# A change to a kernel

A Trainium2 kernel in raw Bass. Each change is traced through the code before it is run; then its result is given, and at the end why.

## The inputs

The reference program's inputs, by name, type and shape:

~~~text
L0_attn_X: float32 [2, 1024, 128]
L0_attn_Wq: float32 [128, 128]
L0_attn_Wv: float32 [128, 128]
L0_attn_q_norm_w: float32 [16, 8]
L0_attn_v_norm_w: float32 [16, 8]
L0_ffn_Wqkv: float32 [6, 128, 3072]
L0_ffn_q_scale: float32 [6, 64]
L0_ffn_k_scale: float32 [6, 64]
L0_ffn_Wo: float32 [6, 1024, 128]
L0_ffn_ln_g: float32 [6, 128]
L0_ffn_ln_b: float32 [6, 128]
L0_ffn_W1: float32 [6, 128, 682]
L0_ffn_b1: float32 [6, 682]
L0_ffn_W2: float32 [6, 341, 128]
L0_ffn_b2: float32 [6, 128]
~~~

## The kernel

This version passes the check below. Parts that the changes do not touch are left out, as marked.

~~~python
from contextlib import ExitStack
import concourse.bass as bass
from concourse import mybir
ALU = mybir.AluOpType
ACT = mybir.ActivationFunctionType
AX = mybir.AxisListType
F32 = mybir.dt.float32
P = 128
LAYERS = 6
BATCH, SEQ = 2, 1024
BPB = SEQ // P
NB = BATCH * BPB
STEPS = LAYERS * NB
HEADS, DH = 16, 64
INNER = HEADS * DH
FT = INNER // P
WIN = 32
NW = P // WIN
FF = 341
FFT = [(0, 128), (128, 128), (256, FF - 256)]
LH, LD = 16, 8
MASKED = -4e37
SCORE_SCALE = 8.0
def bcast(ap, axis, count):
    wide = ap.unsqueeze(axis)
    shape = list(wide.shape)
    shape[axis] = count
    return wide.broadcast_to(shape)
def build(nc, x_in, wqv_in, lin_w_in, wqkv_in, scales_in, wo_in, w1_in, b1_in, w2_in, cols_in,
          square_in, head_in, window_in, rope_in, out):
    with ExitStack() as ctx:
        def sb(name, shape, stack=ctx):
            return stack.enter_context(nc.sbuf_tensor(name, shape, F32))
        def sem(name, stack=ctx):
            return stack.enter_context(nc.semaphore(name))
        x1 = sb("x1", [P, NB, P])
        xT = sb("xT", [P, NB * P])
        square = sb("square", [P, 4, P])
        eps = sb("eps", [P, 2])
        ident, mean_w, causal, head_blocks = (square[:, k, :] for k in range(4))
# ... lines 41 to 44 left out
class Norm:
    def __init__(self, nc, ctx, tag, eps):
        self.eps = eps
        def sb(name, shape):
            return ctx.enter_context(nc.sbuf_tensor(f"{tag}_{name}", shape, F32))
        def sem(name):
            return ctx.enter_context(nc.semaphore(f"{tag}_{name}"))
        self.sq, self.mean, self.var = sb("sq", [P, NB, P]), sb("mean", [P, NB]), sb("var", [P, NB])
        self.std, self.rstd = sb("std", [P, NB]), sb("rstd", [P, NB])
        self.summed, self.meaned, self.centered = sem("summed"), sem("meaned"), sem("centered")
        self.squared, self.varsum, self.rooted = sem("squared"), sem("varsum"), sem("rooted")
        self.inverted, self.done = sem("inverted"), sem("done")
    def vector(self, dve, k, src, dst):
        dve.tensor_reduce(self.mean[:, :], src, AX.X, ALU.add).then_inc(self.summed, 1)
        dve.wait_ge(self.summed, k)
        dve.tensor_scalar(self.mean[:, :], self.mean[:, :], 1.0 / P, None, ALU.mult).then_inc(self.meaned, 1)
        dve.wait_ge(self.meaned, k)
        dve.tensor_tensor(dst, src, bcast(self.mean[:, :], 2, P), ALU.subtract).then_inc(self.centered, 1)
        dve.wait_ge(self.squared, k)
        dve.tensor_reduce(self.var[:, :], self.sq[:, :, :], AX.X, ALU.add).then_inc(self.varsum, 1)
        dve.wait_ge(self.rooted, k)
        dve.reciprocal(self.rstd[:, :], self.std[:, :]).then_inc(self.inverted, 1)
        dve.wait_ge(self.inverted, k)
        dve.tensor_tensor(dst, dst, bcast(self.rstd[:, :], 2, P), ALU.mult).then_inc(self.done, 1)
    def scalar(self, act, k, dst):
        act.wait_ge(self.centered, k)
        act.activation(self.sq[:, :, :], dst, ACT.Square).then_inc(self.squared, 1)
        act.wait_ge(self.varsum, k)
        act.activation(self.std[:, :], self.var[:, :], ACT.Sqrt, scale=1.0 / P, bias=self.eps)\
           .then_inc(self.rooted, 1)
def linear_attention(nc, outer, x_in, wqv_in, lin_w_in, square_in, head_in, x1, xT, square, eps):
    ident, _, causal, head_blocks = (square[:, k, :] for k in range(4))
    HALF = NB // 2
    NH2 = 2 * LH
    with ExitStack() as ctx:
        def sb(name, shape):
            return ctx.enter_context(nc.sbuf_tensor(name, shape, F32))
        def sem(name):
            return ctx.enter_context(nc.semaphore(name))
# ... lines 84 to 103 left out
        ps = ctx.enter_context(nc.psum_tensor("ps_lin", [P, 4096], F32))
# ... lines 105 to 121 left out
        def _(sp):
            sp.dma_start(x[:, :, :], x_in.rearrange("(n p) d -> p n d", p=P)).then_inc(x_loaded, 16)
            sp.dma_start(square[:, :, :], square_in).then_inc(c_loaded, 16)
            sp.dma_start(head_of[:, :], head_in).then_inc(c_loaded, 16)
            sp.dma_start(wqv[:, :], wqv_in).then_inc(w_loaded, 16)
            sp.dma_start(lin_w[:, :], lin_w_in.partition_broadcast(P)).then_inc(w_loaded, 16)
# ... lines 128 to 147 left out
            def score(n, u):
                pe.wait_ge(staged, n + 1)
                pe.wait_ge(heads_cut, n + 1)
                for g in range(4):
                    last = pe.matmul(psa[:, g * 512:(g + 1) * 512], k_feat[:, u, :],
                                     q_heads[:, u, 4 * g:4 * g + 4, :], start=True, stop=True)
                last.then_inc(scored, 1)
# ... lines 155 to 166 left out
            def pair(i, last=False):
                for u in range(2):
                    pe.wait_ge(causal_cut, i + u + 1)
                    if last and u:
                        pe.wait_ge(out_copied, NB - 1)
                    else:
                        score(i + u + 1, 1 - u)
                    outputs(i + u, u)
# ... lines 175 to 196 left out
            def stage(n, u):
                act.activation(k_feat[:, u, :], xnT[:, bass.ds(n * P, P)], ACT.Copy)
                act.activation(q_feat[:, u, :], qT[:, bass.ds(n * P, P)], ACT.Copy)
                act.activation(k_tok[:, u, :], xn[:, bass.ds(n, 1), :].rearrange("p a d -> p (a d)"), ACT.Copy)\
                   .then_inc(staged, 1)
# ... lines 202 to 222 left out
        def _(dve):
            dve.wait_ge(x_loaded, 16)
            norm.vector(dve, 1, x[:, :, :], xn[:, :, :])
            for g, src in enumerate((psb, psa)):
                dve.wait_ge(qv_squared, g + 1)
                dve.tensor_reduce(qvss[:, :], qvsq[:, :, :].rearrange("p n (h d) -> p (n h) d", d=LD),
                                  AX.X, ALU.add).then_inc(qv_summed, 1)
                dve.wait_ge(qv_rooted, g + 1)
                dve.reciprocal(qvr[:, :], qvstd[:, :]).then_inc(qv_inverted, 1)
# ... lines 232 to 236 left out
            def cut_heads(n, u):
                src = qT[:, bass.ds(n * P, P)]
                dve.tensor_tensor(q_heads[:, u, :, :], bcast(src, 1, LH), bcast(head_of[:, :], 2, P),
                                  ALU.mult).then_inc(heads_cut, 1)
            dve.wait_ge(qsT_copied, 1)
            cut_heads(0, 0)
            def step(n, u, last=False):
                if not last:
                    cut_heads(n + 1, 1 - u)
                dve.wait_ge(scored, n + 1)
                dve.tensor_tensor(scores[:, u, :, :], psa.rearrange("p (h q) -> p h q", h=LH),
                                  bcast(causal, 1, LH), ALU.mult).then_inc(causal_cut, 1)
                dve.wait_ge(state_done, n + 1)
                dve.tensor_tensor(delta[:, :], ps_state, head_blocks, ALU.mult).then_inc(delta_cut, 1)
                dve.wait_ge(delta_cut, n + 1)
# ... lines 252 to 267 left out
            dve.wait_ge(norm.done, 2)
            dve.tensor_tensor(x1[:, :, :], x[:, :, :], o[:, :, :], ALU.add).then_inc(x1_summed, 1)
            dve.wait_ge(x1_summed, 1)
            norm.vector(dve, 3, x1[:, :, :], o[:, :, :])
        @block.gpsimd
        def _(pool):
            pool.memset(eps[:, 0:1], 1e-5).then_inc(eps_set, 1)
            pool.memset(eps[:, 1:2], 1e-8).then_inc(eps_set, 1)
            pool.wait_ge(w_loaded, 32)
            for g in range(2):
                pool.wait_ge(qv_scaled, g + 1)
                part = qv[:, g * HALF:(g + 1) * HALF, :]
                pool.tensor_tensor(part, part, bcast(lin_w[:, :], 1, HALF), ALU.mult).then_inc(qv_weighted, 1)
def layers(nc, outer, wqkv_in, scales_in, wo_in, w1_in, b1_in, w2_in, cols_in, window_in, rope_in,
           xT, ident, mean_w, eps):
    with ExitStack() as ctx:
        def sb(name, shape):
            return ctx.enter_context(nc.sbuf_tensor(name, shape, F32))
        def sem(name):
            return ctx.enter_context(nc.semaphore(name))
        def psum(name):
            return ctx.enter_context(nc.psum_tensor(name, [P, 1024], F32))
# ... lines 290 to 305 left out
        rot = sb("rot", [P, 2, 2, HEADS, 2, DH // 2])
# ... lines 307 to 309 left out
        vtok = sb("vtok", [P, 2, 2, FT, DH])
        vwin = sb("vwin", [P, NW, 2, FT, DH])
# ... lines 312 to 316 left out
        pT = sb("pT", [P, FT, P])
        attn = sb("attn", [P, HEADS, DH])
        attnT = sb("attnT", [P, FT, P])
        xp = sb("xp", [P, 2, P])
        xs2 = sb("xs2", [P, P + 1])
        carry2 = sb("carry2", [P, BPB + 1])
        xc = sb("xc", [P, P])
        xcsq = sb("xcsq", [P, P])
        std = sb("std", [P, P])
# ... lines 326 to 328 left out
        gate = sb("gate", [P, 3, P])
        hid = sb("hid", [P, 3, P])
        r0, r1, r2, pm = psum("r0"), psum("r1"), psum("r2"), psum("pm")
        names = (
# ... lines 333 to 338 left out
            "masked maxed summed inverted normed residual1 shifted2 carried2 centered rstd_ready hatted "
            "xn2_ready gated x_ready "
            "cleared_pool max_taken q_added q_scaled k_added k_scaled"
        ).split()
        S = {name: sem(name) for name in names}
        block = ctx.enter_context(nc.Block())
        def runs(n):
            return not isinstance(n, int) or 0 <= n < STEPS
        def slots(u):
            return (r0, r1, r2) if u == 0 else (r0, r2, r1)
        def run(eng, step):
            for n in range(-2, 2):
                step(n, n % 2)
            with eng.Fori(1, STEPS // 2 - 1) as j:
                step(2 * j, 0)
                step(2 * j + 1, 1)
            for n in range(STEPS - 2, STEPS + 2):
                step(n, n % 2)
        def slot(n):
            return xT[:, bass.ds((n % NB) * P, P)]
        @block.sync
        def _(sp):
            sp.dma_start(window[:, :, :], window_in).then_inc(S["tables_loaded"], 16)
            sp.dma_start(rope[:, :, :, :], rope_in).then_inc(S["tables_loaded"], 16)
            sp.dma_start(scales[:, :, :, :], scales_in.partition_broadcast(P)).then_inc(S["tables_loaded"], 16)
            sp.dma_start(cols[:, :, :], cols_in).then_inc(S["tables_loaded"], 16)
            for t, (at, rows) in enumerate(FFT):
                sp.dma_start(b1[0:rows, t, :], b1_in[at:at + rows, :]).then_inc(S["tables_loaded"], 16)
            def load_wqkv(layer):
                sp.dma_start(wqkv[:, bass.ds(layer % 2, 1), :], wqkv_in[bass.ds(layer, 1), :, :]
                             .rearrange("a p n -> p a n")).then_inc(S["wqkv_loaded"], 16)
            def load_wo(layer):
                sp.dma_start(wo[:, :, :], wo_in[bass.ds(layer, 1), :, :]
                             .rearrange("a (f p) n -> p (a f) n", p=P)).then_inc(S["wo_loaded"], 16)
            def load_w1(layer):
                sp.dma_start(w1[:, :], w1_in[bass.ds(layer, 1), :, :].rearrange("a p n -> p (a n)"))\
                  .then_inc(S["w1_loaded"], 16)
            def load_w2(layer):
                for t, (at, rows) in enumerate(FFT):
                    sp.dma_start(w2[0:rows, t, :], w2_in[bass.ds(layer, 1), at:at + rows, :]
                                 .rearrange("a p n -> p (a n)")).then_inc(S["w2_loaded"], 16)
            def spread_v(n, u):
                turn = n + 1 if isinstance(n, int) else sp.snap(n + 1)
                sp.wait_ge(S["v_copied"], turn)
                sp.wait_ge(S["vwin_free"], turn)
                for s in range(2):
                    for w in range(NW):
                        own = vtok[WIN * w:WIN * (w + 1), u, s, :, :]
                        before = vtok[WIN * (w - 1):WIN * w, u, s, :, :] if w else vtok[P - WIN:P, 1 - u, s, :, :]
                        for c, src in enumerate((before, own)):
                            at = DH * s + WIN * c
                            sp.dma_start(vwin[at:at + WIN, w, s, :, :], src).then_inc(S["v_spread"], 16)
            load_wqkv(0)
            load_wo(0)
            load_w1(0)
            load_w2(0)
            sp.wait_ge(S["cleared_pool"], 3)
            spread_v(0, 0)
            spread_v(1, 1)
            with sp.Fori(0, LAYERS - 1) as layer:
                sp.wait_ge(S["v_proj"], NB * layer + 1)
                load_wqkv(layer + 1)
                with sp.Fori(1, NB // 2) as j:
                    spread_v(layer * NB + 2 * j, 0)
                    spread_v(layer * NB + 2 * j + 1, 1)
                used = sp.snap(NB * (layer + 1))
                spread_v(used, 0)
                sp.wait_ge(S["wo_done"], used)
                load_wo(layer + 1)
                spread_v(used + 1, 1)
                sp.wait_ge(S["up_done"], used)
                load_w1(layer + 1)
                sp.wait_ge(S["down_done"], used)
                load_w2(layer + 1)
            with sp.Fori((STEPS - NB) // 2 + 1, STEPS // 2) as j:
                spread_v(2 * j, 0)
                spread_v(2 * j + 1, 1)
        @block.tensor
        def _(pe):
            def project(n, u, k, dst, done):
                pe.wait_ge(S["staged1"], n + 1)
                pe.wait_ge(S["wqkv_loaded"], 16 * (n // NB + 1))
                for c in range(2):
                    w = wqkv[:, bass.ds((n // NB) % 2, 1), k * INNER + c * 512:k * INNER + (c + 1) * 512]
                    last = pe.matmul(dst[:, c * 512:(c + 1) * 512], xs1[:, u, 0:P],
                                     w.rearrange("p a n -> p (a n)"), start=True, stop=True)
                last.then_inc(S[done], 1)
            def transpose_all(dst, src, done):
                for f in range(FT):
                    last = pe.transpose(dst[:, f * P:(f + 1) * P], src[:, f * P:(f + 1) * P], ident)
                last.then_inc(S[done], 1)
            def score(n, u, dst):
                pe.wait_ge(S["qT_copied"], n + 1)
                pe.wait_ge(S["kT_copied"], n + 1)
                for f in range(FT):
                    for w in range(NW):
                        rows = slice(WIN * w, WIN * (w + 1))
                        last = pe.matmul(dst[rows, f * P:(f + 1) * P], qT[:, f, rows],
                                         kT[:, u, f, :, WIN * w:WIN * (w + 2)], start=True, stop=True)
                last.then_inc(S["scores_done"], 1)
            def attend(n, dst):
                pe.wait_ge(S["pT_copied"], n + 1)
                pe.wait_ge(S["v_spread"], 16 * 4 * NW * (n + 1))
                for f in range(FT):
                    for w in range(NW):
                        rows = slice(WIN * w, WIN * (w + 1))
                        last = pe.matmul(dst[rows, f * P:(f + 1) * P], pT[:, f, rows], vwin[:, w, :, f, :],
                                         start=True, stop=True)
                last.then_inc(S["vwin_free"], 1)
            def out_project(n):
                pe.wait_ge(S["attnT_copied"], n + 1)
                pe.wait_ge(S["wo_loaded"], 16 * (n // NB + 1))
                for f in range(FT):
                    last = pe.matmul(pm[:, 512:512 + P], wo[:, f, :], attnT[:, f, :], start=(f == 0),
                                     stop=(f == FT - 1))
                last.then_inc(S["wo_done"], 1)
            def ff_mean(n):
                pe.wait_ge(S["shifted2"], n + 1)
                if not (isinstance(n, int) and n == 0):
                    pe.wait_ge(S["x_ready"], NB + n)
                pe.matmul(pm[:, 0:P], mean_w, xs2[:, 0:P], start=True, stop=True).then_inc(S["mean_done"], 1)
            def ff_var(n):
                pe.wait_ge(S["xc_squared"], n + 1)
                pe.matmul(pm[:, 0:P], mean_w, xcsq[:, :], start=True, stop=True)\
                  .then_inc(S["var_done"], 1)
            def ff_up(n):
                pe.wait_ge(S["xn2_ready"], n + 1)
                if runs(n + 1):
                    pe.wait_ge(S["residual1"], n + 2)
                pe.wait_ge(S["w1_loaded"], 16 * (n // NB + 1))
                for half in range(2):
                    for t, (at, rows) in enumerate(FFT):
                        last = pe.matmul(pm[0:rows, 512 * half + t * P:512 * half + (t + 1) * P],
                                         w1[:, half * FF + at:half * FF + at + rows], xn2[:, :],
                                         start=True, stop=True)
                last.then_inc(S["up_done"], 1)
            def ff_down(n):
                pe.wait_ge(S["gated"], 3 * (n + 1))
                pe.wait_ge(S["w2_loaded"], 48 * (n // NB + 1))
                for t, (at, rows) in enumerate(FFT):
                    last = pe.matmul(pm[:, 0:P], w2[0:rows, t, :], hid[0:rows, t, :], start=(t == 0),
                                     stop=(t == 2))
                last.then_inc(S["down_done"], 1)
            def step(n, u):
                a, b, c = slots(u)
                if runs(n):
                    if isinstance(n, int) and n == 0:
                        pe.wait_ge(S["k_turned"], 3 * 2)
                    score(n, u, c)
                if runs(n - 2):
                    ff_up(n - 2)
                if runs(n + 2):
                    if isinstance(n, int) and n == -1:
                        pe.wait_ge(S["q_turned"], 3)
                    project(n + 2, u, 0, a, "q_proj")
                    project(n + 2, u, 1, b, "k_proj")
                if runs(n + 1):
                    if runs(n):
                        pe.wait_ge(S["masked"], n + 1)
                    else:
                        pe.wait_ge(S["k_turned"], 3)
                    project(n + 1, 1 - u, 2, c, "v_proj")
                if runs(n):
                    pe.wait_ge(S["exped"], n + 1)
                    if runs(n + 2):
                        pe.wait_ge(S["q_turned"], 3 * (n + 3))
                    transpose_all(a, probs[:, :, :].rearrange("p h k -> p (h k)"), "pT_done")
                if runs(n + 1):
                    pe.wait_ge(S["q_scaled"], n + 2)
                    pe.wait_ge(S["v_copied"], n + 2)
                    transpose_all(c, rot[:, 1 - u, 0, :, :, :].rearrange("p h a d -> p (h a d)"), "qT_done")
                if runs(n):
                    if runs(n + 2):
                        pe.wait_ge(S["k_turned"], 3 * (n + 3))
                    attend(n, b)
                if runs(n - 2):
                    ff_down(n - 2)
                if runs(n + 1):
                    if not runs(n):
                        pe.wait_ge(S["q_turned"], 3 * 2)
                    pe.wait_ge(S["k_scaled"], n + 2)
                    transpose_all(a, rot[:, 1 - u, 1, :, :, :].rearrange("p h a d -> p (h a d)"), "kT_done")
                if runs(n - 1):
                    ff_mean(n - 1)
                if runs(n):
                    pe.wait_ge(S["normed"], n + 1)
                    if runs(n + 1):
                        pe.wait_ge(S["qT_copied"], n + 2)
                    transpose_all(c, attn[:, :, :].rearrange("p h d -> p (h d)"), "attnT_done")
                if runs(n - 1):
                    ff_var(n - 1)
                if runs(n):
                    out_project(n)
            run(pe, step)
        @block.scalar
        def _(act):
            def stage(n, u):
                act.wait_ge(S["x_ready"], n + 1)
                if not (isinstance(n, int) and n == 0):
                    act.wait_ge(S["carried1"], n)
                x = slot(n)
                act.activation(xs1[0:64, u, 0:P], x[0:64, :], ACT.Copy)
                act.activation(xs1[64:P, u, 1:P + 1], x[64:P, :], ACT.Copy)
                act.activation(xs1[64:P, u, 0:1], carry1[64:P, bass.ds(n % BPB, 1)], ACT.Copy)\
                   .then_inc(S["staged1"], 1)
                act.activation(carry1[64:P, bass.ds(n % BPB + 1, 1)],
                               xT[64:P, bass.ds((n % NB) * P + P - 1, 1)], ACT.Copy).then_inc(S["carried1"], 1)
            def copy_k(n, u, src):
                act.wait_ge(S["kT_done"], n + 1)
                src = src[:, :].rearrange("p (f t) -> p f t", f=FT)
                for s in range(2):
                    rows = slice(64 * s, 64 * s + 64)
                    act.activation(kT[rows, 1 - u, :, s, 0:WIN], src[rows, :, P - WIN:P], ACT.Copy)
                    last = act.activation(kT[rows, u, :, s, WIN:WIN + P], src[rows, :, :], ACT.Copy)
                last.then_inc(S["kT_copied"], 1)
            def square(n, k, src, proj, done):
                act.wait_ge(S[proj], n + 1)
                act.activation(squares[:, k, :], src[:, :], ACT.Square).then_inc(S[done], 1)
            def copy_v(n, u, src):
                act.wait_ge(S["v_proj"], n + 1)
                if not (isinstance(n, int) and n == 0):
                    act.wait_ge(S["v_spread"], 16 * 4 * NW * n)
                act.activation(vtok[:, u, :, :, :].rearrange("p s f d -> p f s d"),
                               src[:, :].rearrange("p (f s d) -> p f s d", f=FT, s=2), ACT.Copy)\
                   .then_inc(S["v_copied"], 1)
            def root_qk(n):
                act.wait_ge(S["q_summed"], n + 1)
                act.wait_ge(S["k_summed"], n + 1)
                act.activation(norms[:, :, :], ss[:, :, :], ACT.Sqrt).then_inc(S["qk_rooted"], 1)
            def root_var(n):
                act.wait_ge(S["var_done"], n + 1)
                act.activation(std[:, :], pm[:, 0:P], ACT.Sqrt, bias=eps[:, 0:1]).then_inc(S["std_rooted"], 1)
            def exp(n):
                act.wait_ge(S["max_taken"], n + 1)
                act.activation(probs[:, :, :], sm[:, :, :], ACT.Exp, scale=SCORE_SCALE)\
                   .then_inc(S["exped"], 1)
            def copy_out(src, dst, waits, done, n):
                act.wait_ge(S[waits], n + 1)
                act.activation(dst[:, :, :].rearrange("p f t -> p (f t)"), src[:, :], ACT.Copy)\
                   .then_inc(S[done], 1)
            def ff_square(n):
                act.wait_ge(S["centered"], n + 1)
                act.activation(xcsq[:, :], xc[:, :], ACT.Square).then_inc(S["xc_squared"], 1)
            def ff_gelu(n):
                act.wait_ge(S["up_done"], n + 1)
                for t, (at, rows) in enumerate(FFT):
                    last = act.activation(gate[0:rows, t, :], pm[0:rows, 512 + t * P:512 + (t + 1) * P],
                                          ACT.Gelu, bias=b1[0:rows, t, bass.ds(2 * (n // NB) + 1, 1)])
                last.then_inc(S["gelued"], 1)
            def step(n, u):
                a, b, c = slots(u)
                if runs(n + 1):
                    root_qk(n + 1)
                if runs(n - 2):
                    root_var(n - 2)
                if runs(n + 2):
                    square(n + 2, 0, a, "q_proj", "q_squared")
                    square(n + 2, 1, b, "k_proj", "k_squared")
                if runs(n):
                    exp(n)
                if runs(n + 1):
                    copy_v(n + 1, 1 - u, c)
                if runs(n):
                    copy_out(a, pT, "pT_done", "pT_copied", n)
                if runs(n + 1):
                    copy_out(c, qT, "qT_done", "qT_copied", n + 1)
                if runs(n - 2):
                    ff_gelu(n - 2)
                if runs(n + 1):
                    copy_k(n + 1, 1 - u, a)
                if runs(n + 3):
                    stage(n + 3, 1 - u)
                if runs(n - 1):
                    ff_square(n - 1)
                if runs(n):
                    copy_out(c, attnT, "attnT_done", "attnT_copied", n)
            act.wait_ge(S["tables_loaded"], 7 * 16)
# ... lines 616 to 620 left out
        def _(dve):
            def tables(entry, layer, parity):
                dve.tensor_tensor(table[:, bass.ds(parity * BPB + entry, 1), :, :]
                                  .rearrange("p a k d -> p (a k d)"),
                                  rope[:, bass.ds(entry, 1), :, :].rearrange("p a k d -> p (a k d)"),
                                  scales[:, bass.ds(layer, 1), :, :].rearrange("p a k d -> p (a k d)"),
                                  ALU.mult).then_inc(S["tabled"], 1)
            def turn(n, u, k, src, squared, turned, added):
                dve.wait_ge(S[squared], n + 1)
                if not (isinstance(n, int) and n == 0):
                    dve.wait_ge(S[added], n)
                entry = ((n // NB) % 2) * BPB + n % BPB
                cos = table[:, bass.ds(entry, 1), 2 * k, :].rearrange("p a d -> p (a d)")
                v = src[:, :].rearrange("p (h a d) -> p h a d", h=HEADS, a=2)
                dve.tensor_tensor(rot[:, u, k, :, :, :].rearrange("p h a d -> p h (a d)"),
                                  src[:, :].rearrange("p (h d) -> p h d", h=HEADS),
                                  bcast(cos, 1, HEADS), ALU.mult).then_inc(S[turned], 1)
                for a in range(2):
                    sin = table[:, bass.ds(entry, 1), 2 * k + 1, 32 * a:32 * a + 32]\
                        .rearrange("p a d -> p (a d)")
                    dve.tensor_tensor(rot_sin[:, k, :, a, :], v[:, :, 1 - a, :], bcast(sin, 1, HEADS),
                                      ALU.mult).then_inc(S[turned], 1)
            def norm_square(k, summed):
                dve.tensor_reduce(ss[:, k, :], squares[:, k, :].rearrange("p (h d) -> p h d", h=HEADS),
                                  AX.X, ALU.add).then_inc(S[summed], 1)
            def invert_norms(n):
                dve.wait_ge(S["qk_rooted"], n + 1)
                dve.tensor_scalar(norms[:, :, :], norms[:, :, :], 1e-12, None, ALU.max)\
                   .then_inc(S["floored"], 1)
                dve.wait_ge(S["floored"], n + 1)
                dve.reciprocal(rnorm[:, :, :], norms[:, :, :]).then_inc(S["rnorm_ready"], 1)
            def mask(n, u, src):
                dve.wait_ge(S["scores_done"], n + 1)
                m = window[:, bass.ds((n // 2) % 4, 1), :].rearrange("p a k -> p (a k)") if u == 0 \
                    else window[:, 1, :]
                dve.tensor_tensor(sm[:, :, :], src[:, :].rearrange("p (h k) -> p h k", h=HEADS),
                                  bcast(m, 1, HEADS), ALU.add).then_inc(S["masked"], 1)
                dve.wait_ge(S["masked"], n + 1)
                dve.tensor_reduce(rowmax[:, :], sm[:, :, :], AX.X, ALU.max).then_inc(S["maxed"], 1)
            def sums(n):
                dve.wait_ge(S["exped"], n + 1)
                dve.tensor_reduce(rowsum[:, :], probs[:, :, :], AX.X, ALU.add).then_inc(S["summed"], 1)
                dve.wait_ge(S["summed"], n + 1)
                dve.reciprocal(rinv[:, :], rowsum[:, :]).then_inc(S["inverted"], 1)
            def normalise(n, src):
                dve.wait_ge(S["vwin_free"], n + 2)
                dve.wait_ge(S["inverted"], n + 1)
                dve.tensor_tensor(attn[:, :, :], src[:, :].rearrange("p (h d) -> p h d", h=HEADS),
                                  bcast(rinv[:, :], 2, DH), ALU.mult).then_inc(S["normed"], 1)
            def residual1(n, u):
                dve.wait_ge(S["wo_done"], n + 1)
                y, x = pm[:, 512:512 + P], slot(n)
                dve.tensor_tensor(xs2[0:64, 0:P], y[0:64, :], x[0:64, :], ALU.add)
                dve.tensor_tensor(xs2[64:P, 1:P + 1], y[64:P, :], x[64:P, :], ALU.add)
                if not (isinstance(n, int) and n == 0):
                    dve.wait_ge(S["carried2"], n)
                dve.tensor_copy(xs2[64:P, 0:1], carry2[64:P, bass.ds(n % BPB, 1)]).then_inc(S["shifted2"], 1)
                dve.tensor_tensor(xp[:, u, :], y, x, ALU.add).then_inc(S["residual1"], 1)
                dve.wait_ge(S["residual1"], n + 1)
                dve.tensor_copy(carry2[64:P, bass.ds(n % BPB + 1, 1)], xp[64:P, u, P - 1:P])\
                   .then_inc(S["carried2"], 1)
            def center(n):
                dve.wait_ge(S["mean_done"], n + 1)
                dve.tensor_tensor(xc[:, :], xs2[:, 0:P], pm[:, 0:P], ALU.subtract).then_inc(S["centered"], 1)
            def ff_norm(n):
                dve.wait_ge(S["std_rooted"], n + 1)
                dve.reciprocal(rstd[:, :], std[:, :]).then_inc(S["rstd_ready"], 1)
                dve.wait_ge(S["rstd_ready"], n + 1)
                dve.tensor_tensor(xhat[:, :], xc[:, :], rstd[:, :], ALU.mult).then_inc(S["hatted"], 1)
                dve.wait_ge(S["hatted"], n + 1)
                layer = n // NB
                dve.tensor_scalar(xn2[:, :], xhat[:, :], cols[:, 0, bass.ds(layer, 1)],
                                  cols[:, 1, bass.ds(layer, 1)], ALU.mult, ALU.add)\
                   .then_inc(S["xn2_ready"], 1)
            def ff_gate(n):
                dve.wait_ge(S["gelued"], n + 1)
                for t, (at, rows) in enumerate(FFT):
                    dve.scalar_tensor_tensor(out=hid[0:rows, t, :], in0=pm[0:rows, t * P:(t + 1) * P],
                                             scalar=b1[0:rows, t, bass.ds(2 * (n // NB), 1)],
                                             in1=gate[0:rows, t, :], op0=ALU.add, op1=ALU.mult)\
                       .then_inc(S["gated"], 1)
            def residual2(n, u):
                dve.wait_ge(S["down_done"], n + 1)
                dve.scalar_tensor_tensor(out=slot(n), in0=pm[:, 0:P], scalar=cols[:, 2, bass.ds(n // NB, 1)],
                                         in1=xp[:, u, :], op0=ALU.add, op1=ALU.add).then_inc(S["x_ready"], 1)
            def step(n, u):
                a, b, c = slots(u)
                if runs(n + 1):
                    invert_norms(n + 1)
                if runs(n - 1):
                    residual1(n - 1, 1 - u)
                if runs(n - 2):
                    ff_norm(n - 2)
                if runs(n):
                    mask(n, u, c)
                if u == 0 and runs(n) and not (isinstance(n, int) and n >= STEPS - 2):
                    tables((n // 2) % BPB, (n // NB + 1) % LAYERS, (n // NB + 1) % 2)
                if runs(n + 2):
                    if u == 0:
                        dve.wait_ge(S["tabled"], BPB + n // 2 + 1)
                    turn(n + 2, u, 0, a, "q_squared", "q_turned", "q_added")
                    turn(n + 2, u, 1, b, "k_squared", "k_turned", "k_added")
                if runs(n):
                    sums(n)
                if runs(n - 2):
                    ff_gate(n - 2)
                if runs(n + 2):
                    norm_square(0, "q_summed")
                if runs(n):
                    normalise(n, b)
                if runs(n - 2):
                    residual2(n - 2, u)
                if runs(n + 2):
                    norm_square(1, "k_summed")
                if runs(n - 1):
                    center(n - 1)
            dve.memset(carry1[:, :], 0.0).then_inc(S["cleared"], 1)
            dve.memset(carry2[:, :], 0.0).then_inc(S["x_ready"], NB)
            dve.wait_ge(S["tables_loaded"], 7 * 16)
            for entry in range(BPB):
                tables(entry, 0, 0)
            dve.wait_ge(S["tabled"], BPB)
            run(dve, step)
        @block.gpsimd
        def _(pool):
            pool.memset(kT[:, :, :, :, :], 0.0).then_inc(S["cleared_pool"], 1)
            pool.memset(vwin[:, :, :, :, :], 0.0).then_inc(S["vwin_free"], 1)
            pool.memset(vtok[:, :, :, :, :], 0.0).then_inc(S["cleared_pool"], 1)
            pool.memset(xs1[:, :, :], 0.0).then_inc(S["cleared_pool"], 1)
            def add(n, u, k, turned, added):
                pool.wait_ge(S[turned], 3 * (n + 1))
                r = rot[:, u, k, :, :, :].rearrange("p h a d -> p h (a d)")
                pool.tensor_tensor(r, r, rot_sin[:, k, :, :, :].rearrange("p h a d -> p h (a d)"), ALU.add)\
                    .then_inc(S[added], 1)
            def scale(n, u, k, added, scaled):
                pool.wait_ge(S[added], n + 1)
                pool.wait_ge(S["rnorm_ready"], n + 1)
                r = rot[:, u, k, :, :, :].rearrange("p h a d -> p h (a d)")
                pool.tensor_tensor(r, r, bcast(rnorm[:, k, :], 2, DH), ALU.mult).then_inc(S[scaled], 1)
            def take_max(n):
                pool.wait_ge(S["maxed"], n + 1)
                pool.tensor_tensor(sm[:, :, :], sm[:, :, :], bcast(rowmax[:, :], 2, 2 * WIN), ALU.subtract)\
                    .then_inc(S["max_taken"], 1)
            def step(n, u):
                if runs(n + 1):
                    scale(n + 1, 1 - u, 0, "q_added", "q_scaled")
                if runs(n):
                    take_max(n)
                if runs(n + 1):
                    scale(n + 1, 1 - u, 1, "k_added", "k_scaled")
                if runs(n + 2):
                    add(n + 2, u, 0, "q_turned", "q_added")
                    add(n + 2, u, 1, "k_turned", "k_added")
            run(pool, step)
def last_norm(nc, outer, x1, xT, ident, eps, out):
    with ExitStack() as ctx:
        y = ctx.enter_context(nc.sbuf_tensor("y", [P, NB, P], F32))
        ps = ctx.enter_context(nc.psum_tensor("ps_last", [P, NB * P], F32))
        turned = ctx.enter_context(nc.semaphore("turned"))
        added = ctx.enter_context(nc.semaphore("added"))
        stored = ctx.enter_context(nc.semaphore("stored"))
# ... lines 782 to 784 left out
        def _(pe):
            for n in range(NB):
                last = pe.transpose(ps[:, n * P:(n + 1) * P], xT[:, n * P:(n + 1) * P], ident)
            last.then_inc(turned, 1)
        @block.scalar
        def _(act):
            norm.scalar(act, 1, y[:, :, :])
        @block.vector
        def _(dve):
            dve.wait_ge(turned, 1)
            norm.vector(dve, 1, ps[:, :].rearrange("p (n d) -> p n d", n=NB), y[:, :, :])
            dve.wait_ge(norm.done, 1)
            dve.tensor_tensor(y[:, :, :], y[:, :, :], x1[:, :, :], ALU.add).then_inc(added, 1)
        @block.sync
        def _(sp):
            sp.wait_ge(added, 1)
            sp.dma_start(out.rearrange("(n p) d -> p n d", p=P), y[:, :, :]).then_inc(stored, 16)
            sp.wait_ge(stored, 16)
# ... lines 803 to 814 left out
    half = np.arange(0, DH, 2, dtype=np.float32)
# ... lines 816 to 827 left out
def kernel(L0_attn_X, L0_attn_Wq, L0_attn_Wv, L0_attn_q_norm_w, L0_attn_v_norm_w, L0_ffn_Wqkv,
# ... lines 829 to 851 left out
    args = [nc.dram_tensor(name, v.shape, mybir.dt.from_np(v.dtype), kind="ExternalInput").ap()
            for name, v in laid.items()]
    out = nc.dram_tensor("out_x", (BATCH * SEQ, P), F32, kind="ExternalOutput").ap()
# ... lines 855 to 858 left out
~~~

## The check

Each version is built for the chip and then run in the instruction-level simulator with its race detector on. The run must end, and the outputs must be finite and agree with the reference within bounds. A version can fail by a data race, a semaphore race, a deadlock, NaN or inf, wrong values, a read of memory that it has not written, or a refusal by the build. The simulator fills memory that was never written with NaN and refuses most reads of bytes that still belong to an earlier tile. The race detector takes semaphore waits and drains, with what follows from them, as order. Queue order serves between TensorE's matmuls and transposes, except in the row-tile case below; on another engine it does not order a compute instruction's write after an earlier compute instruction's read, whatever the distance. It also counts as data races, when nothing orders them, two engines on one PSUM bank and 32-partition quadrant, reads included; two matmuls from different row tiles of one tiling mode into one bank and quadrant; and two Pool instructions in which different Q7 cores both read or both write the same 16 partitions, the cores being counted from each operand's start partition. A wait on an engine's compute instruction covers its earlier compute instructions. Most reads of SBUF or PSUM bytes last written under another tensor's name are refused, padding included.

## Change 1, to the kernel above

~~~diff
--- before.py
+++ after.py
@@ -19,6 +19,7 @@
 FF = 341
 FFT = [(0, 128), (128, 128), (256, FF - 256)]
 LH, LD = 16, 8
+SPREADS = 16 * 2 * (NW + 1)
 MASKED = -4e37
 SCORE_SCALE = 8.0
 def bcast(ap, axis, count):
@@ -317,7 +318,6 @@
         pT = sb("pT", [P, FT, P])
         attn = sb("attn", [P, HEADS, DH])
         attnT = sb("attnT", [P, FT, P])
-        xp = sb("xp", [P, 2, P])
         xs2 = sb("xs2", [P, P + 1])
         carry2 = sb("carry2", [P, BPB + 1])
         xc = sb("xc", [P, P])
@@ -342,17 +342,18 @@
         ).split()
         S = {name: sem(name) for name in names}
         block = ctx.enter_context(nc.Block())
+        AHEAD, BEHIND = 2, 3
         def runs(n):
             return not isinstance(n, int) or 0 <= n < STEPS
         def slots(u):
             return (r0, r1, r2) if u == 0 else (r0, r2, r1)
         def run(eng, step):
-            for n in range(-2, 2):
+            for n in range(-AHEAD, 4):
                 step(n, n % 2)
-            with eng.Fori(1, STEPS // 2 - 1) as j:
+            with eng.Fori(2, STEPS // 2 - 1) as j:
                 step(2 * j, 0)
                 step(2 * j + 1, 1)
-            for n in range(STEPS - 2, STEPS + 2):
+            for n in range(STEPS - 2, STEPS + BEHIND):
                 step(n, n % 2)
         def slot(n):
             return xT[:, bass.ds((n % NB) * P, P)]
@@ -382,23 +383,25 @@
                 sp.wait_ge(S["v_copied"], turn)
                 sp.wait_ge(S["vwin_free"], turn)
                 for s in range(2):
-                    for w in range(NW):
-                        own = vtok[WIN * w:WIN * (w + 1), u, s, :, :]
-                        before = vtok[WIN * (w - 1):WIN * w, u, s, :, :] if w else vtok[P - WIN:P, 1 - u, s, :, :]
-                        for c, src in enumerate((before, own)):
-                            at = DH * s + WIN * c
-                            sp.dma_start(vwin[at:at + WIN, w, s, :, :], src).then_inc(S["v_spread"], 16)
+                    at = 2 * WIN * s
+                    sp.dma_start(vwin[at:at + WIN, 0, s, :, :], vtok[P - WIN:P, 1 - u, s, :, :])\
+                      .then_inc(S["v_spread"], 16)
+                    sp.dma_start(vwin[at + WIN:at + 2 * WIN, 0, s, :, :], vtok[0:WIN, u, s, :, :])\
+                      .then_inc(S["v_spread"], 16)
+                    for w in range(1, NW):
+                        sp.dma_start(vwin[at:at + 2 * WIN, w, s, :, :],
+                                     vtok[WIN * (w - 1):WIN * (w + 1), u, s, :, :]).then_inc(S["v_spread"], 16)
             load_wqkv(0)
             load_wo(0)
             load_w1(0)
             load_w2(0)
             sp.wait_ge(S["cleared_pool"], 3)
-            spread_v(0, 0)
-            spread_v(1, 1)
+            for n in range(4):
+                spread_v(n, n % 2)
             with sp.Fori(0, LAYERS - 1) as layer:
                 sp.wait_ge(S["v_proj"], NB * layer + 1)
                 load_wqkv(layer + 1)
-                with sp.Fori(1, NB // 2) as j:
+                with sp.Fori(2, NB // 2) as j:
                     spread_v(layer * NB + 2 * j, 0)
                     spread_v(layer * NB + 2 * j + 1, 1)
                 used = sp.snap(NB * (layer + 1))
@@ -406,11 +409,13 @@
                 sp.wait_ge(S["wo_done"], used)
                 load_wo(layer + 1)
                 spread_v(used + 1, 1)
+                spread_v(used + 2, 0)
                 sp.wait_ge(S["up_done"], used)
                 load_w1(layer + 1)
+                spread_v(used + 3, 1)
                 sp.wait_ge(S["down_done"], used)
                 load_w2(layer + 1)
-            with sp.Fori((STEPS - NB) // 2 + 1, STEPS // 2) as j:
+            with sp.Fori((STEPS - NB) // 2 + 2, STEPS // 2) as j:
                 spread_v(2 * j, 0)
                 spread_v(2 * j + 1, 1)
         @block.tensor
@@ -438,7 +443,7 @@
                 last.then_inc(S["scores_done"], 1)
             def attend(n, dst):
                 pe.wait_ge(S["pT_copied"], n + 1)
-                pe.wait_ge(S["v_spread"], 16 * 4 * NW * (n + 1))
+                pe.wait_ge(S["v_spread"], SPREADS * (n + 1))
                 for f in range(FT):
                     for w in range(NW):
                         rows = slice(WIN * w, WIN * (w + 1))
@@ -453,27 +458,27 @@
                                      stop=(f == FT - 1))
                 last.then_inc(S["wo_done"], 1)
             def ff_mean(n):
-                pe.wait_ge(S["shifted2"], n + 1)
-                if not (isinstance(n, int) and n == 0):
-                    pe.wait_ge(S["x_ready"], NB + n)
-                pe.matmul(pm[:, 0:P], mean_w, xs2[:, 0:P], start=True, stop=True).then_inc(S["mean_done"], 1)
+                pe.wait_ge(S["residual1"], n + 1)
+                pe.matmul(pm[:, 512:512 + P], mean_w, xs2[:, 0:P], start=True, stop=True).then_inc(S["mean_done"], 1)
             def ff_var(n):
                 pe.wait_ge(S["xc_squared"], n + 1)
+                if runs(n - 2):
+                    pe.wait_ge(S["x_ready"], NB + n - 1)
                 pe.matmul(pm[:, 0:P], mean_w, xcsq[:, :], start=True, stop=True)\
                   .then_inc(S["var_done"], 1)
-            def ff_up(n):
+            def ff_up(n, dst):
                 pe.wait_ge(S["xn2_ready"], n + 1)
-                if runs(n + 1):
-                    pe.wait_ge(S["residual1"], n + 2)
                 pe.wait_ge(S["w1_loaded"], 16 * (n // NB + 1))
                 for half in range(2):
                     for t, (at, rows) in enumerate(FFT):
-                        last = pe.matmul(pm[0:rows, 512 * half + t * P:512 * half + (t + 1) * P],
+                        last = pe.matmul(dst[0:rows, 512 * half + t * P:512 * half + (t + 1) * P],
                                          w1[:, half * FF + at:half * FF + at + rows], xn2[:, :],
                                          start=True, stop=True)
                 last.then_inc(S["up_done"], 1)
             def ff_down(n):
                 pe.wait_ge(S["gated"], 3 * (n + 1))
+                if runs(n + 1):
+                    pe.wait_ge(S["std_rooted"], n + 2)
                 pe.wait_ge(S["w2_loaded"], 48 * (n // NB + 1))
                 for t, (at, rows) in enumerate(FFT):
                     last = pe.matmul(pm[:, 0:P], w2[0:rows, t, :], hid[0:rows, t, :], start=(t == 0),
@@ -485,11 +490,17 @@
                     if isinstance(n, int) and n == 0:
                         pe.wait_ge(S["k_turned"], 3 * 2)
                     score(n, u, c)
-                if runs(n - 2):
-                    ff_up(n - 2)
+                if runs(n - 3):
+                    if not runs(n):
+                        pe.wait_ge(S["gated"], 3 * (n - 3))
+                    ff_up(n - 3, a)
+                if runs(n - 1):
+                    out_project(n - 1)
                 if runs(n + 2):
                     if isinstance(n, int) and n == -1:
                         pe.wait_ge(S["q_turned"], 3)
+                    if runs(n - 3):
+                        pe.wait_ge(S["gated"], 3 * (n - 2))
                     project(n + 2, u, 0, a, "q_proj")
                     project(n + 2, u, 1, b, "k_proj")
                 if runs(n + 1):
@@ -502,24 +513,27 @@
                     pe.wait_ge(S["exped"], n + 1)
                     if runs(n + 2):
                         pe.wait_ge(S["q_turned"], 3 * (n + 3))
+                    elif runs(n - 3):
+                        pe.wait_ge(S["gated"], 3 * (n - 2))
                     transpose_all(a, probs[:, :, :].rearrange("p h k -> p (h k)"), "pT_done")
                 if runs(n + 1):
                     pe.wait_ge(S["q_scaled"], n + 2)
                     pe.wait_ge(S["v_copied"], n + 2)
                     transpose_all(c, rot[:, 1 - u, 0, :, :, :].rearrange("p h a d -> p (h a d)"), "qT_done")
+                    if runs(n):
+                        pe.wait_ge(S["pT_copied"], n + 1)
+                    else:
+                        pe.wait_ge(S["q_turned"], 3 * 2)
+                    pe.wait_ge(S["k_scaled"], n + 2)
+                    transpose_all(a, rot[:, 1 - u, 1, :, :, :].rearrange("p h a d -> p (h a d)"), "kT_done")
                 if runs(n):
                     if runs(n + 2):
                         pe.wait_ge(S["k_turned"], 3 * (n + 3))
                     attend(n, b)
-                if runs(n - 2):
-                    ff_down(n - 2)
-                if runs(n + 1):
-                    if not runs(n):
-                        pe.wait_ge(S["q_turned"], 3 * 2)
-                    pe.wait_ge(S["k_scaled"], n + 2)
-                    transpose_all(a, rot[:, 1 - u, 1, :, :, :].rearrange("p h a d -> p (h a d)"), "kT_done")
                 if runs(n - 1):
                     ff_mean(n - 1)
+                if runs(n - 3):
+                    ff_down(n - 3)
                 if runs(n):
                     pe.wait_ge(S["normed"], n + 1)
                     if runs(n + 1):
@@ -527,8 +541,6 @@
                     transpose_all(c, attn[:, :, :].rearrange("p h d -> p (h d)"), "attnT_done")
                 if runs(n - 1):
                     ff_var(n - 1)
-                if runs(n):
-                    out_project(n)
             run(pe, step)
         @block.scalar
         def _(act):
@@ -557,7 +569,7 @@
             def copy_v(n, u, src):
                 act.wait_ge(S["v_proj"], n + 1)
                 if not (isinstance(n, int) and n == 0):
-                    act.wait_ge(S["v_spread"], 16 * 4 * NW * n)
+                    act.wait_ge(S["v_spread"], SPREADS * n)
                 act.activation(vtok[:, u, :, :, :].rearrange("p s f d -> p f s d"),
                                src[:, :].rearrange("p (f s d) -> p f s d", f=FT, s=2), ACT.Copy)\
                    .then_inc(S["v_copied"], 1)
@@ -579,10 +591,10 @@
             def ff_square(n):
                 act.wait_ge(S["centered"], n + 1)
                 act.activation(xcsq[:, :], xc[:, :], ACT.Square).then_inc(S["xc_squared"], 1)
-            def ff_gelu(n):
+            def ff_gelu(n, src):
                 act.wait_ge(S["up_done"], n + 1)
                 for t, (at, rows) in enumerate(FFT):
-                    last = act.activation(gate[0:rows, t, :], pm[0:rows, 512 + t * P:512 + (t + 1) * P],
+                    last = act.activation(gate[0:rows, t, :], src[0:rows, 512 + t * P:512 + (t + 1) * P],
                                           ACT.Gelu, bias=b1[0:rows, t, bass.ds(2 * (n // NB) + 1, 1)])
                 last.then_inc(S["gelued"], 1)
             def step(n, u):
@@ -591,25 +603,24 @@
                     root_qk(n + 1)
                 if runs(n - 2):
                     root_var(n - 2)
+                if runs(n - 3):
+                    ff_gelu(n - 3, a)
+                if runs(n):
+                    exp(n)
                 if runs(n + 2):
                     square(n + 2, 0, a, "q_proj", "q_squared")
                     square(n + 2, 1, b, "k_proj", "k_squared")
-                if runs(n):
-                    exp(n)
                 if runs(n + 1):
                     copy_v(n + 1, 1 - u, c)
                 if runs(n):
                     copy_out(a, pT, "pT_done", "pT_copied", n)
                 if runs(n + 1):
                     copy_out(c, qT, "qT_done", "qT_copied", n + 1)
-                if runs(n - 2):
-                    ff_gelu(n - 2)
-                if runs(n + 1):
                     copy_k(n + 1, 1 - u, a)
+                if runs(n - 1):
+                    ff_square(n - 1)
                 if runs(n + 3):
                     stage(n + 3, 1 - u)
-                if runs(n - 1):
-                    ff_square(n - 1)
                 if runs(n):
                     copy_out(c, attnT, "attnT_done", "attnT_copied", n)
             act.wait_ge(S["tables_loaded"], 7 * 16)
@@ -667,21 +678,22 @@
                 dve.wait_ge(S["inverted"], n + 1)
                 dve.tensor_tensor(attn[:, :, :], src[:, :].rearrange("p (h d) -> p h d", h=HEADS),
                                   bcast(rinv[:, :], 2, DH), ALU.mult).then_inc(S["normed"], 1)
-            def residual1(n, u):
+            def residual1(n):
                 dve.wait_ge(S["wo_done"], n + 1)
                 y, x = pm[:, 512:512 + P], slot(n)
                 dve.tensor_tensor(xs2[0:64, 0:P], y[0:64, :], x[0:64, :], ALU.add)
-                dve.tensor_tensor(xs2[64:P, 1:P + 1], y[64:P, :], x[64:P, :], ALU.add)
+                dve.tensor_tensor(xs2[64:P, 1:P + 1], y[64:P, :], x[64:P, :], ALU.add).then_inc(S["shifted2"], 1)
                 if not (isinstance(n, int) and n == 0):
                     dve.wait_ge(S["carried2"], n)
-                dve.tensor_copy(xs2[64:P, 0:1], carry2[64:P, bass.ds(n % BPB, 1)]).then_inc(S["shifted2"], 1)
-                dve.tensor_tensor(xp[:, u, :], y, x, ALU.add).then_inc(S["residual1"], 1)
-                dve.wait_ge(S["residual1"], n + 1)
-                dve.tensor_copy(carry2[64:P, bass.ds(n % BPB + 1, 1)], xp[64:P, u, P - 1:P])\
+                dve.tensor_copy(xs2[64:P, 0:1], carry2[64:P, bass.ds(n % BPB, 1)])
+                dve.wait_ge(S["shifted2"], n + 1)
+                dve.tensor_tensor(x, y, x, ALU.add).then_inc(S["residual1"], 1)
+                dve.tensor_copy(carry2[64:P, bass.ds(n % BPB + 1, 1)], xs2[64:P, P:P + 1])\
                    .then_inc(S["carried2"], 1)
             def center(n):
                 dve.wait_ge(S["mean_done"], n + 1)
-                dve.tensor_tensor(xc[:, :], xs2[:, 0:P], pm[:, 0:P], ALU.subtract).then_inc(S["centered"], 1)
+                dve.tensor_tensor(xc[:, :], xs2[:, 0:P], pm[:, 512:512 + P], ALU.subtract)\
+                   .then_inc(S["centered"], 1)
             def ff_norm(n):
                 dve.wait_ge(S["std_rooted"], n + 1)
                 dve.reciprocal(rstd[:, :], std[:, :]).then_inc(S["rstd_ready"], 1)
@@ -692,29 +704,32 @@
                 dve.tensor_scalar(xn2[:, :], xhat[:, :], cols[:, 0, bass.ds(layer, 1)],
                                   cols[:, 1, bass.ds(layer, 1)], ALU.mult, ALU.add)\
                    .then_inc(S["xn2_ready"], 1)
-            def ff_gate(n):
+            def ff_gate(n, src):
                 dve.wait_ge(S["gelued"], n + 1)
                 for t, (at, rows) in enumerate(FFT):
-                    dve.scalar_tensor_tensor(out=hid[0:rows, t, :], in0=pm[0:rows, t * P:(t + 1) * P],
+                    dve.scalar_tensor_tensor(out=hid[0:rows, t, :], in0=src[0:rows, t * P:(t + 1) * P],
                                              scalar=b1[0:rows, t, bass.ds(2 * (n // NB), 1)],
                                              in1=gate[0:rows, t, :], op0=ALU.add, op1=ALU.mult)\
                        .then_inc(S["gated"], 1)
-            def residual2(n, u):
+            def residual2(n):
                 dve.wait_ge(S["down_done"], n + 1)
+                dve.wait_ge(S["residual1"], n + 1)
                 dve.scalar_tensor_tensor(out=slot(n), in0=pm[:, 0:P], scalar=cols[:, 2, bass.ds(n // NB, 1)],
-                                         in1=xp[:, u, :], op0=ALU.add, op1=ALU.add).then_inc(S["x_ready"], 1)
+                                         in1=slot(n), op0=ALU.add, op1=ALU.add).then_inc(S["x_ready"], 1)
             def step(n, u):
                 a, b, c = slots(u)
+                if runs(n):
+                    mask(n, u, c)
+                if runs(n - 3):
+                    ff_gate(n - 3, a)
                 if runs(n + 1):
                     invert_norms(n + 1)
-                if runs(n - 1):
-                    residual1(n - 1, 1 - u)
                 if runs(n - 2):
                     ff_norm(n - 2)
-                if runs(n):
-                    mask(n, u, c)
                 if u == 0 and runs(n) and not (isinstance(n, int) and n >= STEPS - 2):
                     tables((n // 2) % BPB, (n // NB + 1) % LAYERS, (n // NB + 1) % 2)
+                if runs(n - 1):
+                    residual1(n - 1)
                 if runs(n + 2):
                     if u == 0:
                         dve.wait_ge(S["tabled"], BPB + n // 2 + 1)
@@ -722,18 +737,16 @@
                     turn(n + 2, u, 1, b, "k_squared", "k_turned", "k_added")
                 if runs(n):
                     sums(n)
-                if runs(n - 2):
-                    ff_gate(n - 2)
                 if runs(n + 2):
                     norm_square(0, "q_summed")
                 if runs(n):
                     normalise(n, b)
-                if runs(n - 2):
-                    residual2(n - 2, u)
+                if runs(n - 1):
+                    center(n - 1)
+                if runs(n - 3):
+                    residual2(n - 3)
                 if runs(n + 2):
                     norm_square(1, "k_summed")
-                if runs(n - 1):
-                    center(n - 1)
             dve.memset(carry1[:, :], 0.0).then_inc(S["cleared"], 1)
             dve.memset(carry2[:, :], 0.0).then_inc(S["x_ready"], NB)
             dve.wait_ge(S["tables_loaded"], 7 * 16)
@@ -762,11 +775,10 @@
                 pool.tensor_tensor(sm[:, :, :], sm[:, :, :], bcast(rowmax[:, :], 2, 2 * WIN), ALU.subtract)\
                     .then_inc(S["max_taken"], 1)
             def step(n, u):
+                if runs(n):
+                    take_max(n)
                 if runs(n + 1):
                     scale(n + 1, 1 - u, 0, "q_added", "q_scaled")
-                if runs(n):
-                    take_max(n)
-                if runs(n + 1):
                     scale(n + 1, 1 - u, 1, "k_added", "k_scaled")
                 if runs(n + 2):
                     add(n + 2, u, 0, "q_turned", "q_added")
~~~

### Trace

**Step 1. Inventory, in the diff's order.**
- `SPREADS = 16*2*(NW+1)` is added; `xp` goes; AHEAD/BEHIND are 2, 3. `run` makes int steps -2..3, loops j from 2, and ends at STEPS+2.
- `spread_v`: 10 DMAs instead of 16. SP now calls 0..3 as ints, j from 2, and used..used+3 between the weight loads; the last loop starts at (STEPS-NB)//2+2.
- `attend`, `copy_v`: new `v_spread` counts.
- `ff_mean` moves to pm bank 1 and waits `residual1`. `ff_var` gains an `x_ready` wait. `ff_up`, `ff_gelu`, `ff_gate` use slot a (r0) at n-3. `ff_down` gains a `std_rooted` wait.
- PE step: `out_project(n-1)` early, `gated` waits, kT before `attend`.
- ACT, DVE and Pool steps are reordered. `residual1` writes `slot(n)` in place; `residual2` reads it.

**Step 2. Spread.** Per s: two DMAs for w=0 and three for w=1..3, so 10 in all, 160 counts; SPREADS = 16·2·5 = 160. For w=2, s=1 the merged copy fills partitions 64:128 from vtok 32:96, the same rows as the two old copies. `copy_v(n)` waits 160·n, and spread(n) waits `v_copied` n+1, so counts of two spreads never mix. Counts and rows agree.

**Step 3. Does SP cover each n once?** Ints 0..3; layer 0 j=2..7 gives 4..15; then 16, 17, 18, 19; layer 1 gives 20..31. After layer 4, 80..83; the last loop starts at j=42, n=84, and ends at 95. Parities match.

**Step 4. Can SP's weight waits block a needed spread?** Take used=16. `load_wo` needs `wo_done` 16, out_project(15) at PE step 16, which needs only earlier spreads. Spread 17 follows and serves step 17. `load_w1` needs `up_done` 16, ff_up(15) at PE step 18, near its start; step 17 needed spread 17, and copy_v(18) waits 160·18, which is spread 17. Spread 18 is already issued. Spread 19 waits `v_copied` 20 (ACT step 18) and `vwin_free` 20 (attend(18)), both before ff_down(15) at the same step. `load_w2` then serves ff_down(16) at step 19. No cycle.

**Step 5. Slot a (r0) at step s.** Writers: ff_up(s-3), q projection (s+2), pT(s), kT(s+1).
- ff_up over kT(s): `score(s)` has waited `kT_copied` s+1.
- Projection over ff_up: `gated` 3(s-2), the last gate of s-3, which itself waited `gelued`. At s=3 this is 3.
- pT over q: `q_turned` 3(s+3), and `turn` waited `q_squared`.
- kT over pT: `pT_copied` s+1. At s=-1 it is `q_turned` 6 instead, turn(1), what a holds.
- Tail: s=94, 95 take the `elif` gated wait before pT. At 96 a holds pT(95), and `attend(95)` waited its copy; at 97 and 98 `gated` 3(s-3) covers the preceding gate.

Gelu and gate share r0 only in sequence, through `gelued`.

**Step 6. Slots b and c.** b(s) is c(s-1), holding attnT(s-1). The k projection overwrites it at step s; `out_project(s-1)` stands before it and waits `attnT_copied` s. In the tail, attend(s) also follows that call. score(s) writes b(s-1), read by normalise(s-1); PE waited `normed` s before attnT(s-1). Both hold.

**Step 7. pm bank 1.** out_project(s-1) over the mean read by center(s-2): PE's ff_var(s-2) waited `xc_squared` s-1, which follows `centered` s-1. ff_mean(s-1) over y: `residual1` is incremented by the last reader of y. ACT no longer touches this bank.

**Step 8. pm bank 0.** ff_down(s-3) over var(s-2): `std_rooted` s-1 is root_var(s-2). ff_var(s-1) over down(s-3): `x_ready` NB+s-2 is exactly residual2(s-3). Before any ff_down, ff_var(1) at step 2 over root_var(0): `xc_squared` 2 comes from a later ACT instruction than root_var(0), so it covers it. Last ff_down(95), without guard: `gated` 288 comes from DVE step 98, after residual2(94) at step 97. Each access is ordered.

**Step 9. `residual1` in place.** Two reads of x, the second incrementing `shifted2`; `dve.wait_ge(S["shifted2"], n + 1)` precedes the write of x. The ACT reads of slot(n) in `stage(n)`, its `carry1` copy included, precede `attnT_copied` n+1, which `wo_done` needs. The column-0 copy into xs2 has no increment, but `residual1` is a later DVE increment and ff_mean waits it.

The carry copy reads xs2 column P, covered by `shifted2`, with the value y+x at P-1 as before. Is its read ordered before residual1(n+1) rewrites xs2? ff_norm(n), earlier in that DVE step, waits `std_rooted` n+1, which follows `centered` n+1, issued after the copy. The same wait covers center's read. `carried2` n orders the carry read. All closed.

**Step 10. `residual2` and the next layer.** It reads the slot after `residual1` n+1. stage(n+16) waits `x_ready` n+17 = NB+n+1, its increment. Step 93 of the loop calls stage(96): it waits 97, residual2(80), long done; the upper bound of the loop is the same as before. ff indices in the loop start at 4-3=1, so `n // NB` never sees a negative.

**Step 11. SBUF reuse.** xn2: ff_norm(s-2) follows ff_gate(s-3), whose `gelued` implies `up_done` s-2. gate: gelu(s-3) needs ff_up(s-3), after PE waited `gated` for s-4. hid: residual2(s-4) waited `down_done`. xc: the `hatted` wait covers its last read. std: root_var(s-2) depends on center(s-2), after ff_norm(s-3). xcsq: root_var(s-2) precedes ff_square(s-1). rnorm: mask(s) now precedes invert_norms(s+1), and its `scores_done` implies `k_scaled` s+1. squares: root_qk waits both sums. attnT: the new copy waits `attnT_done` s+1, after out_project(s-1). vtok, pT and qT keep their waits.

**Step 12. Deadlock over one middle step.** score(s) uses ACT step s-1. DVE masks, Pool takes the maximum first. ACT: root_qk uses DVE step s-1, root_var uses PE step s-1, gelu uses ff_up; the gate lets PE project; exp, squares. DVE norms, residual1 (out_project already issued), turns. PE: v, pT, qT, then `k_scaled` s+2, which needs only invert_norms(s+1) and earlier adds; kT, attend. normalise, ff_mean, center, ff_down, residual2; then ff_var needs ff_square, after copy_k, and residual2. DVE's last reduction lets ACT go on. Every edge points backwards. Step 96 runs out_project(95) and ff_mean(95), step 98 the last residual2.

**Step 13. Legality and omissions.** ff_up takes 384 columns per bank half of r0, and rows 0:85 of the third tile are all that is read. DVE and ACT read PSUM legally, with one PSUM input each; partition starts stay at 0 or 64. Pool operands start at 0 and wait for their producers. SBUF shrinks. The start of ACT's stream (lines 616 to 620) and the waits of other left-out lines are unseen; AHEAD stays 2, so the first step is unchanged.

**Step 14. Weighing.** No fault was found. The riskiest new access is ff_up into r0, closed by `score`'s `kT_copied` wait before it and the `gated` waits after it; next is the in-place x, closed by `shifted2`. The forecast is a pass.

Verdict before the run: it passes the check (chance of passing: 88 in 100).

### Result

The version passed the check.

## Why change 1 passed

A near version failed with a data race:

~~~text
RaceCondition: Single-core race (core 0)
WRITE(xT) without proper synchronization with prior op READ(xT) which is DVE instruction #138, but this WRITE is only synchronized with DVE instructions through #136.
Prior Instruction I-2893 : DVE TensorTensor wait:S[wo_done]>=1 out=[dt.float32@xs2_set:[[129, 64], [1, 128]]] in=[dt.float32@pm_set+512:[[1024, 64], [1, 128]], dt.float32@xT_set:[[2048, 64], [1, 128]]] op=AluOpType.add 
Current Instruction I-2896 : DVE TensorTensor out=[dt.float32@xT_set:[[2048, 128], [1, 128]]] in=[dt.float32@pm_set+512:[[1024, 128], [1, 128]], dt.float32@xT_set:[[2048, 128], [1, 128]]] op=AluOpType.add  update:S[residual1]++1
~~~

From that version to this one:

~~~diff
--- before.py
+++ after.py
@@ -687,6 +687,6 @@
                     dve.wait_ge(S["carried2"], n)
                 dve.tensor_copy(xs2[64:P, 0:1], carry2[64:P, bass.ds(n % BPB, 1)])
+                dve.wait_ge(S["shifted2"], n + 1)
                 dve.tensor_tensor(x, y, x, ALU.add).then_inc(S["residual1"], 1)
-                dve.wait_ge(S["shifted2"], n + 1)
                 dve.tensor_copy(carry2[64:P, bass.ds(n % BPB + 1, 1)], xs2[64:P, P:P + 1])\
                    .then_inc(S["carried2"], 1)
~~~

The easiest place to break is the in-place sum in `residual1`. Two `tensor_tensor` instructions read `slot(n)`, and `dve.tensor_tensor(x, y, x, ALU.add)` then overwrites it on the same engine. `dve.wait_ge(S["shifted2"], n + 1)` stands before that write. The second read carries the `shifted2` increment, and a wait on a compute instruction covers the engine's earlier compute instructions, so both reads are ordered.

The near version had that wait one instruction later. Its message names the pair: I-2893, the read of partitions 0:64 with `S[wo_done]>=1` (n = 0), and I-2896, the write of all 128 partitions with the `residual1` increment. The write was synchronized only through DVE #136, while the read is #138. Moving the wait up is the whole difference.

The deciding rule is the check's: queue order on DVE does not order a write after an earlier read. The message applies it. In the earlier kernel the sum went to `xp`, and `slot(n)` was rewritten only in `residual2`, after `down_done`.

On a chip, not run: the Trainium skill calls the VectorE queue strict FIFO, and its measured same-engine hazard is a read after a write. Harm from this write after a read is therefore unlikely, though no run shows it.

The trace in hindsight. The forecast was right. Step 9 decided it: it quotes `dve.wait_ge(S["shifted2"], n + 1)` before the write of x, exactly the line whose place separates the two versions. Recounted: 10 DMAs of 16 in one `spread_v` call give 160, equal to `SPREADS`; ff_gate(s-3) brings `gated` to 3(s-2); residual2(s-3) brings `x_ready` to NB+s-2; `stage(96)` waits 97, met by residual2(80). The pass agrees with the closed doubts on r0 sharing, both `pm` banks and the weight-load order in the simulator. Step 13 states that ACT's lines 616 to 620 are unseen and rests its remark about the first step on AHEAD staying 2.

To carry over. When a separate result buffer is dropped and a DVE instruction overwrites its own input tile, check that a wait covering every earlier DVE read of that tile stands before the write, not merely before the next read.
